# A change to a kernel

A Trainium2 kernel in raw Bass. Each change is traced through the code before it is run; then its result is given, and at the end why.

## The inputs

From the reference program:

~~~python
kernel_name = 'mk_early_fusion_d1_tok_img1024_r4_052d98'
~~~

The reference program's inputs, by name, type and shape:

~~~text
x: float32 [64, 3, 96, 96]
txt: float32 [64, 77, 256]
L0_tok_pixel_masks: float32 [4, 1, 168, 168]
L0_tok_conv_w: float32 [256, 3, 14, 14]
L0_tok_class_emb: float32 [256]
L0_tok_la_ln_q_g: float32 [256]
L0_tok_la_ln_q_b: float32 [256]
L0_tok_la_wq: float32 [256, 256]
L0_tok_la_ln_kv_g: float32 [256]
L0_tok_la_ln_kv_b: float32 [256]
L0_tok_la_wkv: float32 [256, 512]
L0_tok_la_proj_w: float32 [256, 256]
L0_tok_la_proj_b: float32 [256]
L0_tok_ga_ln_q_g: float32 [256]
L0_tok_ga_ln_q_b: float32 [256]
L0_tok_ga_wq: float32 [256, 256]
L0_tok_ga_ln_kv_g: float32 [256]
L0_tok_ga_ln_kv_b: float32 [256]
L0_tok_ga_wkv: float32 [256, 512]
L0_tok_ga_proj_w: float32 [256, 256]
L0_tok_ga_proj_b: float32 [256]
L0_tok_mod_w: float32 [256, 256]
L0_tok_mod_b: float32 [256]
L0_attn_ln_g: float32 [256]
L0_attn_ln_b: float32 [256]
L0_attn_w_qkv: float32 [256, 768]
L0_attn_b_qkv: float32 [768]
L0_attn_w_rel: float32 [16, 16]
L0_attn_w_out: float32 [256, 256]
L0_attn_b_out: float32 [256]
L0_ffn_expert_weights: float32 [2048, 2]
L0_ffn_expert_indices: int32 [2048, 2]
L0_ffn_w1_A: float32 [512, 256]
L0_ffn_w1_B: float32 [512, 1024]
L0_ffn_w2_A: float32 [512, 1024]
L0_ffn_w2_B: float32 [512, 256]
~~~

## The kernel

This version passes the check below. Parts that the changes do not touch are left out, as marked.

~~~python
from contextlib import ExitStack
import math
import numpy as np
import concourse.bass as bass
from concourse import mybir
F32, I32, U16 = mybir.dt.float32, mybir.dt.int32, mybir.dt.uint16
ALU = mybir.AluOpType
ACT = mybir.ActivationFunctionType
X = mybir.AxisListType.X
NB, CIN, IMG = 64, 3, 96
C = 256
PS, CS, WIN = 14, 3, 2
NW = CS * CS
HW = WIN * WIN
TXT, T = 77, 82
H8, DH8 = 8, 32
NH, HD = 16, 16
HG, NT = 4, 4
GW = HG * T
NE, RANK, FF, TOPK = 8, 64, 1024, 2
NTOK = 2048
NTILE = 39
# ... lines 23 to 26 left out
H_LOADS = ((0, 3), (3, 6), (6, 20), (20, 30), (30, 41))
# ... lines 28 to 39 left out
def tokenizer_block(nc, ctx, S, I, R, A, L, big, pout, cout, ident_all, banks):
# ... lines 41 to 59 left out
    def sb(name, shape, dt=F32):
        return ctx.enter_context(nc.sbuf_tensor(name, shape, dt))
# ... lines 62 to 74 left out
    early = sb("early", [128, 4 * 4 * T])
# ... lines 76 to 97 left out
    def stat_of(item):
        kind, h, k = item
# ... lines 100 to 104 left out
    def sync(sp):
        sp.dma_start(cwT[:], I["conv_rows"]).then_inc(S["conv_in"], 16)
        for k, (lo, hi) in enumerate(GROUPS):
# ... lines 108 to 138 left out
        sp.dma_start(R["slot_rows"].rearrange("(j p) c -> p j c", p=128),
                     A["xh"][:, 0, :].bitcast(U16).unsqueeze(1).to_broadcast([128, NTILE, 2 * C])).then_inc(S["rows_set"], 16)
# ... lines 141 to 148 left out
        for k, (lo, hi) in enumerate(H_LOADS[:NFIRST]):
            sp.dma_start(H[:, lo:hi, :], R["fused"][128 * lo:128 * hi, :].rearrange("(n p) c -> p n c", p=128)).then_inc(S["h_in%d" % k], 16)
# ... lines 151 to 212 left out
    def tensor(te):
# ... lines 214 to 246 left out
        def project(n):
            kind = items[n][0]
            te.wait_ge(S["xT_ready"], n + 1)
            if n >= 2:
                te.wait_ge(S["proj_read"], n - 1)
            if kind in ("kv", "q"):
                te.wait_ge(S["w_scaled"], 4)
            else:
                te.wait_ge(S["gw_scaled"], 4)
            bank = PS8[6 + n % 2]
            if kind == "lg":
                te.wait_ge(S["wgs_ready"], 2)
                for c in range(2):
                    te.matmul(bank[0:H8, C:C + 128], wgs[:, c, :], xT[:, n % 2, c, :], start=(c == 0), stop=(c == 1))
            w = {"kv": wkv, "q": wq, "gq": gwq, "lg": gwkv}[kind]
            lo = C if kind == "lg" else 0
            for c in range(2):
                mm = te.matmul(bank[:, 0:C], xT[:, n % 2, c, :], w[:, c, lo:lo + C], start=(c == 0), stop=(c == 1))
            if kind == "kv":
                h = items[n][1]
                before = [m for m in range(n % 2, n, 2) if items[m][0] == "kv" and items[m][1] == h]
                if before:
                    te.wait_ge(S["v_read"], v_count[items[before[-1]]])
                te.wait_ge(S["pe_ready"], 9 * h + 9)
                for c in range(2):
                    mm = te.matmul(PS8[n % 2][:, 0:C], xT[:, n % 2, c, :], w[:, c, C:2 * C], start=(c == 0), stop=(c == 1))
            mm.then_inc(S["proj_ps"], 1)
# ... lines 274 to 285 left out
        def quarter(k):
# ... lines 287 to 291 left out
            te.wait_ge(S["psQ_act"], 3)
# ... lines 293 to 411 left out
    def scalar(act):
        def copy_pe(n):
# ... lines 414 to 417 left out
            act.activation(pe[:, n % 9, :], PS8[n % 2][:, 0:C], ACT.Copy).then_inc(S["pe_ready"], 1)
        def copy_xT(n):
# ... lines 420 to 422 left out
            act.activation(xT[:, n % 2, :, :], PS8[2 + n % 2][:, 0:256].rearrange("p (c t) -> p c t", c=2), ACT.Copy).then_inc(S["xT_ready"], 1)
        def copy_v(n):
# ... lines 425 to 428 left out
            act.activation(kv_half[h][:, k, C:2 * C], PS8[n % 2][:, 0:C], ACT.Copy).then_inc(S["v_read"], 1)
# ... lines 430 to 432 left out
        def copy_aggT(h):
            act.wait_ge(S["tail_ps"], 7 * h + 1)
            act.activation(aggT[:], PS8[4][:, 0:256].rearrange("p (c t) -> p c t", c=2), ACT.Copy).then_inc(S["tail_act"], 1)
        def copy_loutT(h):
            act.wait_ge(S["tail_ps"], 7 * h + 3)
            act.activation(loutT[:], PS8[4][:, 0:256].rearrange("p (c t) -> p c t", c=2), ACT.Copy).then_inc(S["tail_act"], 1)
# ... lines 439 to 441 left out
        def copy_gaggT(h):
            act.wait_ge(S["tail_ps"], 7 * h + 6)
            act.activation(gaggT[:], PS8[5][:, 0:2 * HB].rearrange("p (c b) -> p c b", c=2), ACT.Copy).then_inc(S["tail_act"], 1)
        def copy_token(n):
            act.wait_ge(S["xT_done"], n + 1)
            act.activation(A["hT"][:, :, 128 * n:128 * n + 128], token_room(n).rearrange("p (c t) -> p c t", c=2),
                           ACT.Copy).then_inc(S["psQ_act"], 1)
# ... lines 449 to 452 left out
        for k, w in ((0, wq), (1, wkv)):
            for c in range(2):
                act.activation(w[:, c, :], w[:, c, :], ACT.Copy, scale=gain(k, c)).then_inc(S["w_scaled"], 1)
# ... lines 456 to 458 left out
        for n in range(10):
# ... lines 460 to 462 left out
            if n == 7:
                act.wait_ge(S["shift_ps"], 2)
                for c in range(2):
                    act.activation(gwq[:, c, :], gwq[:, c, :], ACT.Copy, scale=gain(2, c)).then_inc(S["gw_scaled"], 1)
                for c in range(2):
                    act.activation(gwkv[:, c, C:2 * C], gwkv[:, c, C:2 * C], ACT.Copy, scale=gain(3, c)).then_inc(S["gw_scaled"], 1)
# ... lines 469 to 479 left out
        for n in range(11, 22):
# ... lines 481 to 483 left out
            if n == 12:
                act.wait_ge(S["bias_ps"], 1)
                for c in range(2):
                    ins = act.activation(wqkv[:, c, :], wqkv[:, c, :], ACT.Copy, scale=cols[:, 16 + c:17 + c])
                ins.then_inc(S["wqkv_scaled"], 1)
            if n == 13:
                global_exponent(0)
            if n == 14:
                act.wait_ge(S["bias_read"], 1)
                act.activation(A["bvb"][:], cols[:, 24:26].unsqueeze(2).to_broadcast([128, 2, 128]), ACT.Copy).then_inc(S["bvb_ready"], 1)
            if n == 16:
                copy_gaggT(0)
            if n == 17:
                act.wait_ge(S["a_w_in"], 16 * 7)
                act.wait_ge(S["a_step"], 2)
                for a in range(2):
                    for t in range(2):
                        act.activation(A["qadd"][:, a, t, :], A["qrel"][:, a, :], ACT.Identity, bias=A["bown"][:, a, t:t + 1])
                        ins = act.activation(A["kadd"][:, a, t, :], A["kt0"][:, a, :], ACT.Identity, bias=A["bown"][:, a, 2 + t:3 + t],
                                             scale=A["wrel"][:, a, t, 0:1])
                ins.then_inc(S["kadd_half"], 1)
        for n in range(3):
            copy_token(n)
    def vector(v):
        def rchain(ins):
            rchain.n += 1
            ins.then_inc(S["r_step"], 1)
# ... lines 511 to 519 left out
        for e in range(NE):
            ins = v.tensor_scalar(hit[:, e, :], ec[:], float(e), None, ALU.is_equal)
        ins.then_inc(S["r_hit"], 1)
# ... lines 523 to 550 left out
        def chain(ins):
            chain.n += 1
            ins.then_inc(S["tk_step"], 1)
# ... lines 554 to 567 left out
        def normalise(n):
            kind, h, k = items[n]
# ... lines 570 to 575 left out
        def consume(n):
            kind, h, k = items[n]
# ... lines 578 to 593 left out
        def softmax_shift():
            chain(v.tensor_scalar(sc[:], sc[:], float(C) ** -0.5, None, ALU.mult))
            chain(v.tensor_reduce(sx[:], sc[:].rearrange("p n h -> p h n"), X, ALU.max))
            v.tensor_tensor(sc[:], sc[:], sx[:].unsqueeze(1).to_broadcast([128, NW, H8]), ALU.subtract).then_inc(S["sc_shifted"], 1)
# ... lines 598 to 606 left out
        def token_stats(n):
            v.wait_ge(S["h_in%d" % sum(n >= lo for lo, _ in H_LOADS[1:])], 16)
# ... lines 609 to 611 left out
        def normal_stats(n):
            v.wait_ge(S["h_in%d" % sum(n >= lo for lo, _ in H_LOADS[1:])], 16)
# ... lines 614 to 622 left out
        def read_quarter(k):
# ... lines 624 to 627 left out
            for a in range(2):
                ins = v.scalar_tensor_tensor(out=dst[:, 0, a, t, :].rearrange("p (b t) -> p b t", b=4),
# ... lines 630 to 632 left out
            ins.then_inc(S["psQ_dve"], 1)
# ... lines 634 to 648 left out
        def global_shift(h):
            s3 = sg[:].rearrange("p (w b) -> p w b", w=HW)
            chain(v.tensor_reduce(sgx[:], s3.rearrange("p w b -> p b w"), X, ALU.max))
            v.tensor_tensor(s3, s3, sgx[:].unsqueeze(1).to_broadcast([H8, HW, HB]), ALU.subtract).then_inc(S["sg_shifted"], 1)
        def global_divide(h):
# ... lines 654 to 657 left out
            v.tensor_tensor(s3, s3, sgr[:].unsqueeze(1).to_broadcast([H8, HW, HB]), ALU.mult).then_inc(S["sg_ready"], 1)
        def global_weigh(h):
            v.wait_ge(S["tail_ps"], 7 * h + 5)
            g3 = gv[:].rearrange("p (h d) -> p h d", h=H8)
            v.tensor_tensor(g3, g3, PS8[4][:, 0:H8].unsqueeze(2).to_broadcast([128, H8, DH8]), ALU.mult).then_inc(S["prodg_ready"], 1)
# ... lines 663 to 667 left out
        for k in range(4):
            v.tensor_copy(shiftb[:, k, :, :], shift(k).unsqueeze(2).to_broadcast([128, 2, 128])).then_inc(S["shiftb_ready"], 1)
# ... lines 670 to 720 left out
        for c in range(2):
            ins = v.tensor_scalar(wgs[:, c, :], wgs0[:, c, :], gain(3, c), None, ALU.mult)
        ins.then_inc(S["wgs_ready"], 1)
        mean_patch(1)
        for n in range(11, 22):
# ... lines 726 to 741 left out
            if n == 15:
# ... lines 743 to 745 left out
                v.tensor_scalar(A["ownq"][:], A["own"][:], float(HD) ** -0.5, None, ALU.mult).then_inc(S["a_step"], 1)
                global_weigh(0)
                v.wait_ge(S["a_step"], 1)
                for a in range(2):
                    v.tensor_scalar(A["bown"][:, a, 0:2], cols[:, 20:22], A["ownq"][:, a:a + 1], None, ALU.mult)
                    ins = v.tensor_scalar(A["bown"][:, a, 2:4], cols[:, 22:24], A["own"][:, a:a + 1], None, ALU.mult)
                ins.then_inc(S["a_step"], 1)
# ... lines 753 to 756 left out
            if n == 18:
                v.wait_ge(S["kadd_half"], 1)
                for a in range(2):
                    for t in range(2):
                        ins = v.scalar_tensor_tensor(out=A["kadd"][:, a, t, :], in0=A["kt1"][:, a, :], scalar=A["wrel"][:, a, t, 1:2],
                                                     in1=A["kadd"][:, a, t, :], op0=ALU.mult, op1=ALU.add)
                ins.then_inc(S["a_step"], 1)
# ... lines 764 to 777 left out
    return (sync, gpsimd, tensor, scalar, vector), {"early": early, "cwT": cwT, "wq": wq, "wkv": wkv, "gwq": gwq}
LATE = ("agg", "aggT", "loutT", "lout", "wpj", "wmod", "gwkv", "gwpj", "gv", "mod_row", "gbv_row", "cls_row", "bkv_row", "xn", "xT", "qv",
        "sc", "sx", "ssum", "rsum", "stats", "mv", "rs", "sg", "sgx", "sgs", "sgr", "sel", "gaggT", "wgs", "bs", "pe")
def late_space(room, big):
    taken = [0]
    def part(parts, *shape):
        size = math.prod(shape)
# ... lines 785 to 791 left out
    L = {"agg": part(128, C), "aggT": part(128, 2, 128), "loutT": part(128, 2, 128), "lout": part(128, 2, C),
# ... lines 793 to 801 left out
def attention_space(sb):
    QT = 4 * T
    A = {"cols": sb("cols", [128, 26]), "wqkv": sb("wqkv", [128, 2, 3 * C]), "mhalf": sb("mhalf", [128, 3]),
# ... lines 805 to 807 left out
         "qadd": sb("qadd", [128, 2, 2, T]), "kadd": sb("kadd", [128, 2, 2, T]),
         "stats": sb("a_stats", [128, 2, 6]), "mv": sb("a_mv", [128, 4, 2]), "rst": sb("a_rst", [128, 4]),
         "mv6": sb("a_mv6", [128, 6, 2]), "rst6": sb("a_rst6", [128, 6]),
         "vs": sb("vs", [128, 3, NH, 32]), "xh": sb("xh", [128, 3, C]), "hT": sb("hT", [128, 2, 1024]), "qk": sb("qk_space", [128, 2, 8 * QT])}
    A["qT"], A["kT"] = (A["qk"][:, k, :].rearrange("p (r a t n) -> p r a t n", r=2, a=2, t=2) for k in range(2))
    return A
LATE_USES = (("agg", 9), ("local", 10), ("lout", 11), ("patch", 12), ("norm", 12), ("logits", 13), ("shares", 15), ("pooled", 16), ("class", 17))
LATE_END = 18
def attention_and_experts(nc, ctx, S, I, R, A, L, W, H, pc, ident_all, out, banks, old):
    NTL = NB * T // 128
    NQ = NB // 4
    QT = 4 * T
    RH, RA, RV = 1024, 512, 3
    tiles_of = [(QT * (q + 1) - 1) // 128 for q in range(NQ)]
    turn_at = [NB * n // NTL - 9 for n in range(NTL)]
    last_of = [(128 * n + 127) // T for n in range(NTL)]
    def turned(b):
        return [n for n in range(NTL) if turn_at[n] == b]
    def projected(b):
# ... lines 827 to 833 stand in the diff
        a = lo % ring
        first = min(size, ring - a)
        return [(a, 0, first)] + ([(0, first, size - first)] if first < size else [])
    uses = [("xT", n) for n in range(3)] + [("qk", j) for j in range(4)] + [("val", 0)] + [("xT", n) for n in range(3, 6)]
    for b in range(NB + 6):
        earlier = [("turn", 4 * (b - 1) + g) for g in range(HG)] if 0 <= b - 1 < NB else []
        uses += earlier[0:1] + [("xT", n) for n in turned(b)]
        uses += [("val", n) for n in valued(b)]
        uses += [("spare", 0)] if NTL - 2 in projected(b) else []
        uses += earlier[1:2] + [("project", n) for n in projected(b)] + ([("low", 0)] if b == NB else []) + earlier[2:3]
# ... lines 844 to 846 left out
        uses += [(kind, 0) for kind, at in LATE_USES if at == b]
        uses += earlier[3:4]
    place = {use: k for k, use in enumerate(uses)}
    to_act = ("xT", "val", "project")
    by_act = {use: 1 + sum(u[0] in to_act for u in uses[:k]) for k, use in enumerate(uses) if use[0] in to_act}
    by_dve = {use: 1 + sum(u[0] == "qk" for u in uses[:k]) for k, use in enumerate(uses) if use[0] == "qk"}
    def sb(name, shape, dt=F32):
        return ctx.enter_context(nc.sbuf_tensor(name, shape, dt))
    wqkv, wout, out_row, mhalf = A["wqkv"], A["wout"], A["out_row"], A["mhalf"]
# ... lines 856 to 867 stand in the diff
    fx = old["wq"]; est = sb("e_stats", [128, 6]); emv = sb("e_mv", [128, 2, 2]); ers = sb("e_rs", [128, 2])
    psS, psQ, psO = banks[:, 0:HG, :], banks[:, HG:HG + 3, :], banks[:, HG + 3, :]
    tokens = out.rearrange("b t c -> (b t) c")
    HB = NB // 2
    fused = R["fused"].rearrange("(b t) c -> b t c", t=T)
    NF, U = FF // 128, 4
    NPAIR = (NTILE + 1) // 2
    WA, WB = W["WA"], W["WB"]
# ... lines 876 to 881 left out
    yv = old["cwT"][:, 0:4, :]
    planes = yv.rearrange("p r c -> p (r c)").bitcast(U16).rearrange("p (r k n) -> p r k n", r=4, k=4)
    fx_words = fx[:].rearrange("p r c -> p (r c)").bitcast(U16).rearrange("p (r k n l) -> p r k n l", r=2, k=2, l=2)
    turned_first, turned_next = (a[:, 0:4 * C].bitcast(U16).rearrange("p (r h k t) -> p r h k t", r=2, h=2, k=4)
                                 for a in (yv.rearrange("p r c -> p (r c)"), A["vs"][:].rearrange("p r h e -> p (r h e)")))
# ... lines 887 to 910 left out
    def sync(sp):
        def load(b):
# ... lines 913 to 920 left out
            if LATE_END <= b < LATE_END + 2:
                k = NFIRST + b - LATE_END
                lo, hi = H_LOADS[k]
                sp.dma_start(H[:, lo:hi, :], R["fused"][128 * lo:128 * hi, :].rearrange("(n p) c -> p n c", p=128)).then_inc(S["h_in%d" % k], 16)
# ... lines 925 to 928 left out
        def turn_pair(p):
            if p < 2:
                for k in range(2):
# ... lines 932 to 1010 stand in the diff
        for u in range(U):
            sp.wait_ge(S["y_sent%d" % u], 16 * len(range(u, NTILE, U)))
        rows = R["rows"][0:NTOK * TOPK, :].rearrange("(n p k) c -> p n k c", p=128, k=TOPK)
# ... lines 1014 to 1019 left out
    def gpsimd(pool):
        def weigh_windows(lo, hi):
            vals = L["kv"][:, lo:hi, C:2 * C].rearrange("p n (h d) -> p n h d", h=H8)
            pool.wait_ge(S["sc_divided"], 1)
            pool.tensor_tensor(vals, vals, L["sc"][:, lo:hi, :].unsqueeze(3).to_broadcast([128, hi - lo, H8, DH8]), ALU.mult).then_inc(S["weighed"], 1)
        def add_windows(step):
            vals = L["kv"][:, :, C:2 * C]
            pool.wait_ge(S["weighed"], 3 + step)
            if step == 0:
                ins = pool.tensor_tensor(vals[:, 0:4, :], vals[:, 0:4, :], vals[:, 4:8, :], ALU.add)
            elif step == 1:
                ins = pool.tensor_tensor(vals[:, 0:2, :], vals[:, 0:2, :], vals[:, 2:4, :], ALU.add)
            elif step == 2:
                ins = pool.tensor_tensor(vals[:, 0, :], vals[:, 0, :], vals[:, 1, :], ALU.add)
            else:
                ins = pool.tensor_tensor(L["agg"], vals[:, 0, :], vals[:, 8, :], ALU.add)
            ins.then_inc(S["weighed"], 1)
# ... lines 1037 to 1059 left out
        def add_project(n):
            pool.wait_ge(S["psQ_act"], by_act["project", n])
            pool.wait_ge(S["h_rowed"], n + 1)
            pool.tensor_tensor(H[:, n, :], H[:, n, :], po[:, n % 2, :], ALU.add).then_inc(S["res_ready"], 1)
# ... lines 1064 to 1073 left out
        def place_rows(n, k):
            if n == 0 and k == 0:
                pool.wait_ge(S["rows_set"], 16)
            pool.wait_ge(S["fx_ready"], n + 1)
            pool.indirect_dma_start(out=R["slot_rows"], out_offset=bass.IndirectOffsetOnAxis(R["slot_of"][:, TOPK * n + k:TOPK * n + k + 1], 0),
                                    in_=planes[:, n % 2, :, :].rearrange("p k n -> p (k n)"), in_offset=None).then_inc(S["fx_sent%d" % (n % 2)], 16)
# ... lines 1080 to 1086 stand in the diff
                add_windows(0)
            if b == 7:
                add_windows(1)
# ... lines 1090 to 1095 left out
            if b == 2:
                pool.wait_ge(S["r_listed"], 16 * NN)
                pool.dma_start(R["slot_entry"][:], R["list"]).then_inc(S["r_list_in"], 16)
            for n in projected(b - 1):
                add_project(n)
            for n in turned(b + 1):
                if n not in early:
# ... lines 1103 to 1114 left out
        def scatter(j):
            if j == 0:
                pool.wait_ge(S["r_list_in"], 16)
            pool.wait_ge(S["y_ready"], j // 2 + 1)
            pool.indirect_dma_start(out=R["rows"], out_offset=bass.IndirectOffsetOnAxis(R["slot_entry"][:, j:j + 1], 0),
                                    in_=yv[:, j % 4, :], in_offset=None).then_inc(S["y_sent%d" % (j % 4)], 16)
# ... lines 1121 to 1126 stand in the diff
            if k >= 3:
                before = uses[k - 3]
                if before[0] == "qk":
# ... lines 1130 to 1132 left out
                elif before[0] == "low":
# ... lines 1134 to 1152 left out
                else:
                    te.wait_ge(S["psQ_act"], by_act[before])
# ... lines 1155 to 1160 left out
        def qk(q, j):
            te.wait_ge(S["psQ_act"], by_act["xT", tiles_of[q]])
# ... lines 1163 to 1168 left out
        def val(n):
            te.wait_ge(S["psQ_act"], by_act["xT", n])
# ... lines 1171 to 1193 left out
        def weigh(b):
            te.wait_ge(S["probT_ready"], 4 * b + 4)
            te.wait_ge(S["v_in%d" % (b % 4)], 16 * v_pieces[b])
            if b == 0:
                te.wait_ge(S["proj_read"], 22)
            te.wait_ge(S["sums_copied"], b)
            for t in range(2):
# ... lines 1201 to 1212 stand in the diff
            mm.then_inc(S["project_done"], 1)
        def two_halves(use, left, right):
            free(use)
# ... lines 1216 to 1223 left out
        def late(b):
# ... lines 1225 to 1246 left out
            if b == 15:
                te.wait_ge(S["sg_ready"], 2)
                free(("shares", 0))
                te.transpose(bank(("shares", 0))[:, 0:H8], L["sg"], ident_all[0:H8, 0:H8]).then_inc(S["tail_ps"], 1)
# ... lines 1251 to 1262 left out
        def low(p):
            te.wait_ge(S["f_xT_ready"], p + 1)
            te.wait_ge(S["wa_ready"], p + 1)
            if p == 0:
                free(("low", 0))
            else:
                te.wait_ge(S["t1_ready"], p)
            if p == 1:
                te.wait_ge(S["probT_ready"], 4 * NB)
            room = bank(("low", 0)) if p == 0 else psT1
            for c in range(2):
                for h in halves(p):
                    mm = te.matmul(room[RANK * h:RANK * h + RANK, 0:128], wa[:, p % 2, h, c * RANK:c * RANK + RANK], pair_xT[:, p % 2, h, c, :],
                                   start=(c == 0), stop=(c == 1))
            mm.then_inc(S["t1_ps"], 1)
        def hidden(p):
            te.wait_ge(S["t1_ready"], p + 1)
            te.wait_ge(S["wb_ready"], p + 1)
            if p == 0:
                te.wait_ge(S["shifted"], 2 * NB)
            else:
                te.wait_ge(S["gelu_ready"], 2 * p)
            for f in range(NF):
                for h in halves(p):
                    rows = slice(RANK * h, RANK * h + RANK)
                    mm = te.matmul(psH[:, f // 4, h, f % 4 * 128:f % 4 * 128 + 128], wb[rows, p % 2, f * 128:f * 128 + 128],
                                   t1T[rows, p % 2, :], start=True, stop=True)
                if f % 4 == 3:
                    mm.then_inc(S["h_ps"], 1)
        def down(p):
            if p == 0:
                te.wait_ge(S["sums_copied"], NB)
            else:
                te.wait_ge(S["t2_ready"], p)
            for f in range(NF):
                if f % 4 == 0:
                    te.wait_ge(S["gelu_ready"], 2 * p + f // 4 + 1)
                for h in halves(p):
                    mm = te.matmul(psT2[RANK * h:RANK * h + RANK, 0:128], wa[:, p % 2, h, 128 + f * RANK:128 + f * RANK + RANK], act_hT[:, h, f, :],
                                   start=(f == 0), stop=(f == NF - 1))
            mm.then_inc(S["t2_ps"], 1)
# ... lines 1304 to 1309 stand in the diff
            for h in halves(p):
                rows = slice(RANK * h, RANK * h + RANK)
                mm = te.matmul(psU[:, h, 0:C], t2[rows, p % 2, :], wb[rows, p % 2, FF:FF + C], start=True, stop=True)
            mm.then_inc(S["y_ps"], 1)
        for b in range(NB):
            scores(b)
            if b == 0:
                val(0)
# ... lines 1318 to 1325 left out
            for n in valued(b):
                val(n)
# ... lines 1328 to 1343 left out
        low(0)
        turn(NB - 1, 2)
        turn(NB - 1, 3)
        hidden(0)
        weigh(NB - 1)
        low(1)
# ... lines 1350 to 1367 stand in the diff
            act.wait_ge(S["xT_done"], n + 1)
            gone, a = n - RH // 128, 128 * n % RH
            if gone >= 0:
                act.wait_ge(S["val_done"], gone + 1)
                act.wait_ge(S["qk_done"], 4 * ((128 * gone + 127) // QT + 1))
            act.activation(hT[:, :, a:a + 128], bank(("xT", n))[:, 0:256].rearrange("p (c t) -> p c t", c=2),
                           ACT.Copy).then_inc(S["psQ_act"], 1)
# ... lines 1375 to 1389 stand in the diff
                act.wait_ge(S["res_ready"], n - 1)
            act.activation(po[:, n % 2, :], bank(("project", n))[:, 0:C], ACT.Copy).then_inc(S["psQ_act"], 1)
        def exponent(b, half):
# ... lines 1393 to 1395 left out
        def copy_probT(b, g):
            act.wait_ge(S["turn_done"], 4 * b + g + 1)
            if g == 0 and b >= 2:
                act.wait_ge(S["weigh_done"], b - 1)
            act.activation(probT[:, b % 2, g, :, :].rearrange("p s t -> p (s t)"), bank(("turn", 4 * b + g))[0:T, 0:4 * T],
                           ACT.Copy).then_inc(S["probT_ready"], 1)
        def split(n):
# ... lines 1403 to 1405 left out
            act.activation(planes[:, n % 2, :, :].rearrange("p (k l) n -> p k l n", l=2), fx_words[:, n % 2, :, :, :].rearrange("p k n l -> p k l n"), ACT.Copy).then_inc(S["fx_ready"], 1)
        def copy_pair(p):
            n = len(halves(p))
            act.wait_ge(S["pair_turned%d" % (p % 2)], turned_pairs(p))
            if p >= 2:
                act.wait_ge(S["t1_ps"], p - 1)
            if p == 0:
                act.wait_ge(S["tok_out0"], 16 * 5)
                act.wait_ge(S["tok_out1"], 16 * 5)
            act.activation(pair_words[:, p % 2, 0:n, :, :, :].rearrange("p h c t l -> p (h c) t l"),
                           xT_planes(p)[:, 0:n, :, :].rearrange("p h (c l) t -> p (h c) t l", l=2), ACT.Copy).then_inc(S["f_xT_ready"], 1)
        def copy_t1(p):
            act.wait_ge(S["t1_ps"], p + 1)
            if p >= 2:
                act.wait_ge(S["h_ps"], 2 * (p - 1))
            if p == 0:
                act.wait_ge(S["fx_sent0"], 16 * NX // 2 * TOPK)
                act.wait_ge(S["fx_sent1"], 16 * NX // 2 * TOPK)
            room = bank(("low", 0)) if p == 0 else psT1
            act.activation(t1T[used(p), p % 2, :], room[used(p), 0:128], ACT.Copy).then_inc(S["t1_ready"], 1)
        def gelu(p, part):
            n = len(halves(p))
            act.wait_ge(S["h_ps"], 2 * p + part + 1)
            if p >= 1:
                act.wait_ge(S["t2_ps"], p)
            act.activation(act_hT[:, 0:n, 4 * part:4 * part + 4, :], psH[:, part, 0:n, :].rearrange("p h (f t) -> p h f t", f=4),
                           ACT.Gelu).then_inc(S["gelu_ready"], 1)
        def copy_y(p):
            n = len(halves(p))
            act.wait_ge(S["y_ps"], p + 1)
            if p >= 2:
                for h in range(2):
                    act.wait_ge(S["y_sent%d" % (2 * (p % 2) + h)], 16 * (p // 2))
            act.activation(yv[:, 2 * (p % 2):2 * (p % 2) + n, :], psU[:, 0:n, 0:C], ACT.Copy).then_inc(S["y_ready"], 1)
        def late(b):
# ... lines 1441 to 1443 left out
            if b == 9:
                act.wait_ge(S["tail_ps"], 8)
                act.activation(L["aggT"], bank(("agg", 0))[:, 0:256].rearrange("p (c t) -> p c t", c=2), ACT.Copy).then_inc(S["tail_act"], 1)
            if b == 11:
                act.wait_ge(S["tail_ps"], 10)
                act.activation(L["loutT"], bank(("lout", 0))[:, 0:256].rearrange("p (c t) -> p c t", c=2), ACT.Copy).then_inc(S["tail_act"], 1)
            if b == 12:
                act.wait_ge(S["xT_ps"], 23)
                act.activation(L["xT"][:, 0, :, :], bank(("norm", 0))[:, 0:256].rearrange("p (c t) -> p c t", c=2), ACT.Copy).then_inc(S["xT_ready"], 1)
# ... lines 1453 to 1455 left out
            if b == 16:
                act.wait_ge(S["tail_ps"], 13)
                act.activation(L["gaggT"], bank(("pooled", 0))[:, 0:2 * HB].rearrange("p (c b) -> p c b", c=2), ACT.Copy).then_inc(S["tail_act"], 1)
# ... lines 1459 to 1461 left out
        for b in range(NB):
# ... lines 1463 to 1487 left out
            if b in (NB - 4, NB - 2):
                copy_pair((b - NB + 4) // 2)
# ... lines 1490 to 1492 left out
        copy_t1(0)
        copy_probT(NB - 1, 2)
        copy_probT(NB - 1, 3)
        gelu(0, 0)
        copy_sums(NB - 1)
        gelu(0, 1)
        copy_t1(1)
# ... lines 1500 to 1513 stand in the diff
                copy_t1(p + 1)
# ... lines 1515 to 1520 stand in the diff
                act.wait_ge(S["yg_in%d" % (n // 2)], 16)
            act.activation(yg(n, 1), yg(n, 1), ACT.Copy,
                           scale=R["weight"][:, 2 * n + 1:2 * n + 2]).then_inc(S["second_weighed"], 1)
    def vector(v):
        def normal_stats(n):
            if n >= 4:
                v.wait_ge(S["xh_ready"], n - 3)
            v.wait_ge(S["h_in%d" % sum(n >= lo for lo, _ in H_LOADS[1:])], 16)
# ... lines 1529 to 1531 left out
        def read_qk(q, j):
# ... lines 1533 to 1536 left out
            for a in range(2):
                ins = v.scalar_tensor_tensor(out=dst[:, q % 2, a, t, :].rearrange("p (b t) -> p b t", b=4),
                                             in0=bank(("qk", 4 * q + j))[:, 0:QT].rearrange("p (b t) -> p b t", b=4),
                                             scalar=scal[:, a:a + 1], in1=add[:, a, t, :].unsqueeze(1).to_broadcast([128, 4, T]),
                                             op0=ALU.mult, op1=ALU.add)
            ins.then_inc(S["psQ_dve"], 1)
        def shift(b, half):
# ... lines 1544 to 1549 left out
            v.tensor_tensor(prob[:, b % 2, 2 * half:2 * half + 2, :, :], s4,
                            mx[:, half, :, :].unsqueeze(3).to_broadcast([T, 2, 4, T]), ALU.subtract).then_inc(S["shifted"], 1)
        def expert_stats(n):
            v.wait_ge(S["res_ready"], n + 1)
            if n >= 2:
                v.wait_ge(S["fx_normed"], n - 1)
# ... lines 1556 to 1573 stand in the diff
        def own_wa(p, owners):
            if p >= 2:
                v.wait_ge(S["t2_ps"], p - 1)
            for h, e in enumerate(owners):
                ins = v.tensor_copy(wa[:, p % 2, h, :], WA[:, bass.ds(e, 1), :].rearrange("p a c -> p (a c)"))
            ins.then_inc(S["wa_ready"], 1)
        def own_wb(p, owners):
            if p >= 2:
                v.wait_ge(S["y_ps"], p - 1)
            for h, e in enumerate(owners):
                for part in range(2):
                    ins = v.tensor_copy(wb[RANK * h:RANK * h + RANK, p % 2, 640 * part:640 * part + 640],
                                        WB[RANK * part:RANK * part + RANK, bass.ds(e, 1), :].rearrange("p a c -> p (a c)"))
            ins.then_inc(S["wb_ready"], 1)
        def copy_t2(p):
            v.wait_ge(S["t2_ps"], p + 1)
            if p >= 2:
                v.wait_ge(S["y_ps"], p - 1)
            if p == 0:
                v.wait_ge(S["fx_sent0"], 16 * NX // 2 * TOPK)
                v.wait_ge(S["fx_sent1"], 16 * NX // 2 * TOPK)
            v.tensor_copy(t2[used(p), p % 2, :], psT2[used(p), 0:128]).then_inc(S["t2_ready"], 1)
        def own_step(ins):
            own_step.n += 1
            ins.then_inc(S["late_step"], 1)
            v.wait_ge(S["late_step"], own_step.n)
        own_step.n = 0
        def late(b):
# ... lines 1602 to 1607 left out
            if b == 1:
                own_step(v.tensor_scalar(sc, sc, float(C) ** -0.5, None, ALU.mult))
                own_step(v.tensor_reduce(L["sx"], sc.rearrange("p n h -> p h n"), X, ALU.max))
                v.tensor_tensor(sc, sc, L["sx"].unsqueeze(1).to_broadcast([128, NW, H8]), ALU.subtract).then_inc(S["sc_shifted"], 1)
            if b == 2:
# ... lines 1613 to 1615 left out
                v.tensor_tensor(sc, sc, L["rsum"].unsqueeze(1).to_broadcast([128, NW, H8]), ALU.mult).then_inc(S["sc_divided"], 1)
# ... lines 1617 to 1628 left out
            if b == 13:
# ... lines 1630 to 1633 left out
                v.tensor_tensor(s3, s3, L["sgx"].unsqueeze(1).to_broadcast([H8, HW, HB]), ALU.subtract).then_inc(S["sg_shifted"], 1)
            if b == 14:
                v.wait_ge(S["tail_act"], 7)
                own_step(v.tensor_reduce(L["sgs"], s3.rearrange("p w b -> p b w"), X, ALU.add))
                own_step(v.reciprocal(L["sgr"], L["sgs"]))
                v.tensor_tensor(s3, s3, L["sgr"].unsqueeze(1).to_broadcast([H8, HW, HB]), ALU.mult).then_inc(S["sg_ready"], 1)
            if b == 15:
# ... lines 1641 to 1643 left out
                v.tensor_tensor(g3, g3, bank(("shares", 0))[:, 0:H8].unsqueeze(2).to_broadcast([128, H8, DH8]), ALU.mult).then_inc(S["prodg_ready"], 1)
# ... lines 1645 to 1647 left out
        early = [n for n in range(NTL) if turn_at[n] - 2 < 0]
        owners = {}
        for b in range(NB):
            if b == NB - 1:
# ... lines 1652 to 1662 stand in the diff
            if b == 0:
                late(0)
                read_qk(1, 0)
            if (b + 1) // 4 + 1 < NQ:
                read_qk((b + 1) // 4 + 1, (b + 1) % 4)
            if b > 0:
                late(b)
# ... lines 1670 to 1701 stand in the diff
                v.scalar_tensor_tensor(out=xg[:, k, :], in0=yg(k, 0), scalar=R["weight"][:, 2 * k:2 * k + 1],
                                       in1=xg[:, k, :], op0=ALU.mult, op1=ALU.add).then_inc(S["first_added"], 1)
# ... lines 1704 to 1707 left out
def shape_constants():
    half = HD // 2
    pos = np.arange(T, dtype=np.float64)[None, :]
    freq = np.exp(np.arange(0, HD, 2, dtype=np.float64) * (-np.log(10000.0) / HD))[:, None]
# ... lines 1712 to 1714 left out
    for a in range(2):
        for g in range(HG):
            mine, lo = 32 * g + HD * a, 32 * g + HD * (1 - a)
            own[mine:mine + HD, a] = 1.0
            qrel[lo:lo + half, a], qrel[lo + half:lo + HD, a] = sin, cos
# ... lines 1720 to 1745 left out
def relative_rows(w_rel):
    half = HD // 2
    laid = np.zeros((128, 2, 2, 2), np.float32)
    for a in range(2):
        for g in range(HG):
            for k in range(2):
                lo = 32 * g + HD * (1 - a) + half * k
                for t in range(2):
                    for par in range(2):
                        laid[lo:lo + half, a, t, par] = w_rel[par::2, 8 * t + 2 * g + a]
    return laid
def build(nc, I, out):
    with ExitStack() as ctx:
        S = Semaphores(nc, ctx)
# ... lines 1760 to 1766 stand in the diff
             "weight": ctx.enter_context(nc.sbuf_tensor("entry_weight", [128, NTOK // 128 * TOPK], F32)),
             "tile_expert": ctx.enter_context(nc.sbuf_tensor("tile_expert", [128, NSLOT], I32)),
# ... lines 1769 to 1772 left out
        with ExitStack() as front:
            def sb(name, shape, dt=F32):
                return front.enter_context(nc.sbuf_tensor(name, shape, dt))
            A = attention_space(sb)
            big = front.enter_context(nc.sbuf_tensor("big", [128, 18 * 5 * 128], F32))
# ... lines 1778 to 1781 left out
            L = late_space(room, big)
            banks = front.enter_context(nc.psum_tensor("banks", [128, 8, 512], F32))
            first, old = tokenizer_block(nc, front, S, I, R, A, L, big, pout, cout, ident_all, banks)
# ... lines 1785 to 1808 left out
def kernel(**inputs):
# ... lines 1810 to 1812 left out
    arrays, I = {}, {}
    def give(name, a):
        a = np.ascontiguousarray(a)
        arrays["in_" + name] = a
        I[name] = nc.dram_tensor("in_" + name, a.shape, mybir.dt.from_np(a.dtype), kind="ExternalInput").ap()
# ... lines 1818 to 1838 left out
~~~

## The check

Each version is built for the chip and then run in the instruction-level simulator with its race detector on. The run must end, and the outputs must be finite and agree with the reference within bounds. A version can fail by a data race, a semaphore race, a deadlock, NaN or inf, wrong values, a read of memory that it has not written, or a refusal by the build. The simulator fills memory that was never written with NaN and refuses most reads of bytes that still belong to an earlier tile. The race detector takes semaphore waits and drains, with what follows from them, as order. Queue order serves between TensorE's matmuls and transposes, except in the row-tile case below; on another engine it does not order a compute instruction's write after an earlier compute instruction's read, whatever the distance. It also counts as data races, when nothing orders them, two engines on one PSUM bank and 32-partition quadrant, reads included; two matmuls from different row tiles of one tiling mode into one bank and quadrant; and two Pool instructions in which different Q7 cores both read or both write the same 16 partitions, the cores being counted from each operand's start partition. A wait on an engine's compute instruction covers its earlier compute instructions. Most reads of SBUF or PSUM bytes last written under another tensor's name are refused, padding included.

## Change 1, to the kernel above

~~~diff
--- before.py
+++ after.py
@@ -827,7 +827,11 @@
         return [n for n in range(NTL) if last_of[n] == b - 6]
     first_of = [128 * n // T for n in range(NTL)]
     tiles_under = [range(T * b // 128, (T * b + T - 1) // 128 + 1) for b in range(NB)]
-    v_pieces = [sum(len(tiles_under[k]) for k in range(b % 4, b + 1, 4)) for b in range(NB)]
+    VROWS = 96
+    def value_parts(b):
+        whole = T * b + VROWS <= 128 * (tiles_under[b][-1] + 1)
+        return [(0, VROWS)] if whole else [(0, T - T % 16), (T - T % 16, T)]
+    v_pieces = [sum(len(value_parts(k)) for k in range(b % 4, b + 1, 4)) for b in range(NB)]
     def valued(b):
         return [n for n in range(NTL) if first_of[n] == b + 1]
     def pieces(lo, size, ring):
@@ -856,12 +860,12 @@
     wv = wqkv[:, :, 2 * C:3 * C]
     own, ownq, qadd, kadd = A["own"], A["ownq"], A["qadd"], A["kadd"]
     stats, mv, rst, xh, hT, qT, kT = A["stats"], A["mv"], A["rst"], A["xh"], A["hT"], A["qT"], A["kT"]
-    vs = A["vs"]; vv = sb("vv", [T, 4, NH, 32])
+    vs = A["vs"]; vv = sb("vv", [VROWS, 4, NH, 32])
     mx = sb("mx", [T, 2, 2, 4])
     prob_all = sb("prob", [128, 2 * HG * 4 * T])
     prob = prob_all[0:T, :].rearrange("p (r g s t) -> p r g s t", r=2, g=HG, s=4); probT = sb("probT", [T, 2, HG, 4, T])
     SLOTS, PIECE = 4, T // 2
-    sums = old["early"][:].rearrange("p (n c) -> p n c", n=SLOTS); den = sb("den", [4 * NH // 2, 2, PIECE]); share = sb("share", [128, 2, 2 * T])
+    sums = old["early"][:].rearrange("p (m k n t) -> p m k n t", m=2, k=4, n=2); den = sb("den", [4 * NH, PIECE]); share = sb("share", [128, 2, 2 * T])
     attT = old["wkv"]
     po = old["gwq"]
     NX, NN = NTOK // 128, NTOK // 128 * TOPK
@@ -932,79 +936,82 @@
                     sp.wait_ge(S["fx_sent%d" % k], 16 * NX // 2 * TOPK)
             elif p < 4:
                 sp.wait_ge(S["pair_turned%d" % (p % 2)], turned_pairs(p - 2))
-                for k in range(4):
-                    sp.wait_ge(S["v_in%d" % k], 16 * v_pieces[NB - 4 + k])
+                for n in range(NTL - RV, NTL):
+                    sp.wait_ge(S["vals_sent%d" % (n % 4)], 16 * (n // 4 + 1))
             else:
                 sp.wait_ge(S["f_xT_ready"], p - 1)
             for h in halves(p):
                 j = 2 * p + h
                 sp.dma_start_transpose(xT_planes(p)[:, h, :, :], R["slot_rows"][128 * j:128 * j + 128, :]).then_inc(S["pair_turned%d" % (p % 2)], 16)
-        def gather_den(b):
-            sp.wait_ge(S["sums_copied"], b + 1)
-            sp.dma_start(den[:, b % 2, :], sums[HD:128:32, b % SLOTS, :].rearrange("g (p i) -> g p i", i=PIECE)).then_inc(S["den_in%d" % (b % 2)], 16)
-        def send_shares(b):
-            sp.wait_ge(S["rden_ready"], b + 1)
-            if b >= 2:
-                sp.wait_ge(S["share_in%d" % (b % 2)], 16 * (b // 2))
-            sp.dma_start(R["shares"][b % 2, :].rearrange("(p i) -> p i", i=PIECE), den[:, b % 2, :]).then_inc(S["rden_out%d" % (b % 2)], 16)
-        def pack(lo, hi):
+        def gather_den(m):
+            sp.wait_ge(S["sums_copied"], 2 * m + 2)
+            sp.dma_start(den[:], sums[HD:128:32, m % 2, :, :, :].rearrange("g k n t -> g (k n t)").rearrange("g (j i) -> g j i", i=PIECE)).then_inc(S["den_in"], 16)
+        def pack(m):
+            sp.wait_ge(S["den_in"], 16 * (m + 1))
             for g in range(HG):
-                sp.dma_start(sums[32 * g + HD:32 * g + 32, lo % SLOTS:hi % SLOTS + 1, 0:2 * T],
-                             sums[32 * g:32 * g + HD, lo % SLOTS:hi % SLOTS + 1, 2 * T:4 * T]).then_inc(S["packed%d" % (lo // 2 % 2)], 16)
-        def spread_shares(b):
-            sp.wait_ge(S["rden_out%d" % (b % 2)], 16 * (b // 2 + 1))
-            if b >= 2:
-                sp.wait_ge(S["attT_ready"], b - 1)
-            sp.dma_start(share[:, b % 2, :], R["shares"][b % 2, :].rearrange("(k i) -> k i", i=2 * T).unsqueeze(1).to_broadcast([8, HD, 2 * T])
-                         ).then_inc(S["share_in%d" % (b % 2)], 16)
+                sp.dma_start(sums[32 * g + HD:32 * g + 32, m % 2, 0:2, :, :].rearrange("p k n t -> p (k n t)"),
+                             sums[32 * g:32 * g + HD, m % 2, 2:4, :, :].rearrange("p k n t -> p (k n t)")).then_inc(S["packed%d" % (m % 2)], 16)
+        def send_shares(m):
+            sp.wait_ge(S["rden_ready"], m + 1)
+            if m >= 1:
+                sp.wait_ge(S["share_in"], 16 * m)
+            sp.dma_start(R["shares"].rearrange("(p i) -> p i", i=PIECE), den[:]).then_inc(S["rden_out"], 16)
+        def spread_shares(m):
+            sp.wait_ge(S["rden_out"], 16 * (m + 1))
+            if m >= 1:
+                sp.wait_ge(S["attT_ready"], m)
+            sp.dma_start(share[:].rearrange("p c t -> p (c t)"), R["shares"].rearrange("(k i) -> k i", i=4 * T).unsqueeze(1).to_broadcast([8, HD, 4 * T])
+                         ).then_inc(S["share_in"], 16)
+        def send_values(n):
+            sp.wait_ge(S["psQ_act"], by_act["val", n])
+            sp.dma_start(R["values"][128 * n:128 * n + 128, :], vs[:, n % RV, :, :].rearrange("p h e -> p (h e)")).then_inc(S["vals_sent%d" % (n % 4)], 16)
+        def load_values(b):
+            n = tiles_under[b][-1]
+            sp.wait_ge(S["vals_sent%d" % (n % 4)], 16 * (n // 4 + 1))
+            if b >= 4:
+                sp.wait_ge(S["weigh_done"], b - 3)
+            for lo, hi in value_parts(b):
+                sp.dma_start(vv[lo:hi, b % 4, :, :].rearrange("p h e -> p (h e)"), R["values"][T * b + lo:T * b + hi, :]).then_inc(S["v_in%d" % (b % 4)], 16)
         def store(n):
             sp.wait_ge(S["res_ready"], n + 1)
             if n >= NX + 4:
                 sp.wait_ge(S["res_sent%d" % (n % 4)], 16 * (R["sent"](n) - 1))
             sp.dma_start(tokens[128 * n:128 * n + 128, :], H[:, n, :]).then_inc(S["res_sent%d" % (n % 4)], 16)
         for b in range(-1, NB):
-            if b >= 4:
-                spread_shares(b - 4)
-            if b >= 2:
-                gather_den(b - 2)
+            if b >= 0:
+                load_values(b)
+            if b >= 4 and b % 2 == 0:
+                pack(b // 2 - 2)
+                send_shares(b // 2 - 2)
+            if b >= 3 and b % 2 == 1:
+                gather_den(b // 2 - 1)
             for n in valued(b):
-                sp.wait_ge(S["psQ_act"], by_act["val", n])
-                for k in range(first_of[n], last_of[n] + 1):
-                    lo, hi = max(128 * n, T * k), min(128 * n + 128, T * k + T)
-                    if k >= 4:
-                        sp.wait_ge(S["weigh_done"], k - 3)
-                    sp.dma_start(vv[lo - T * k:hi - T * k, k % 4, :, :], vs[lo - 128 * n:hi - 128 * n, n % RV, :, :]).then_inc(S["v_in%d" % (k % 4)], 16)
-            if b >= 3:
-                send_shares(b - 3)
-                if b % 2 == 0:
-                    pack(b - 4, b - 3)
+                send_values(n)
             load(b)
             for n in projected(b - 1):
                 if n >= NX:
                     store(n)
+            if b >= 4 and b % 2 == 0:
+                spread_shares(b // 2 - 2)
             if b in (NB - 8, NB - 6, NB - 2, NB - 1):
                 turn_pair((NB - 8, NB - 6, NB - 2, NB - 1).index(b))
-        spread_shares(NB - 4)
-        send_shares(NB - 3)
-        pack(NB - 4, NB - 3)
         for n in projected(NB - 1):
             store(n)
-        gather_den(NB - 2)
-        spread_shares(NB - 3)
-        send_shares(NB - 2)
-        pack(NB - 2, NB - 2)
-        gather_den(NB - 1)
-        spread_shares(NB - 2)
-        sp.wait_ge(S["packed1"], 64 * (NB // 4))
-        send_shares(NB - 1)
-        pack(NB - 1, NB - 1)
-        spread_shares(NB - 1)
+        pack(NB // 2 - 2)
+        send_shares(NB // 2 - 2)
+        gather_den(NB // 2 - 1)
+        spread_shares(NB // 2 - 2)
+        pack(NB // 2 - 1)
+        send_shares(NB // 2 - 1)
+        spread_shares(NB // 2 - 1)
+        store(NTL - 4)
         turn_pair(4)
-        for n in range(NTL - 4, NTL - 1):
-            store(n)
-        turn_pair(5)
+        store(NTL - 3)
+        for p in range(5, 8):
+            turn_pair(p)
+        store(NTL - 2)
         store(NTL - 1)
-        for p in range(6, NPAIR):
+        for p in range(8, NPAIR):
             turn_pair(p)
         for n in range(NB * T // 128 - 4, NB * T // 128):
             sp.wait_ge(S["res_sent%d" % (n % 4)], 16 * R["sent"](n))
@@ -1080,7 +1087,7 @@
         early = [n for n in range(NTL) if turn_at[n] - 1 < 0]
         for n in early[6:]:
             prepare(n)
-        for b in range(NB + 7):
+        for b in range(NB + 4):
             if b in (3, 4, 5):
                 weigh_windows(3 * (b - 3), 3 * (b - 3) + 3)
             if b == 6:
@@ -1121,6 +1128,9 @@
         for p in range(NPAIR):
             for h in halves(p):
                 scatter(2 * p + h)
+            if p == 1:
+                add_project(NTL - 2)
+                add_project(NTL - 1)
     def tensor(te):
         def free(use):
             k = place[use]
@@ -1201,12 +1211,14 @@
                 for a in range(2):
                     for g in range(HG):
                         lo = 2 * T * a + T * t
-                        mm = te.matmul(psO[32 * g:32 * g + 32, lo:lo + T], vv[:, b % 4, 8 * t + 2 * g + a, :],
+                        mm = te.matmul(psO[32 * g:32 * g + 32, lo:lo + T], vv[0:T, b % 4, 8 * t + 2 * g + a, :],
                                        probT[:, b % 2, g, 2 * t + a, :], start=True, stop=True, tile_position=(0, 32 * g))
             mm.then_inc(S["weigh_done"], 1)
         def project(n):
-            te.wait_ge(S["attT_ready"], last_of[n] + 1)
+            te.wait_ge(S["attT_ready"], last_of[n] // 2 + 1)
             free(("project", n))
+            if n >= NTL - 2:
+                te.wait_ge(S["y_ready"], 2)
             a = 128 * n % RA
             for c in range(2):
                 mm = te.matmul(bank(("project", n))[:, 0:C], attT[:, c, a:a + 128], wout[:, c, :], start=(c == 0), stop=(c == 1))
@@ -1304,6 +1316,8 @@
         def result(p):
             te.wait_ge(S["t2_ready"], p + 1)
             if p == 0:
+                te.wait_ge(S["psQ_act"], by_act["project", NTL - 3])
+            if p == 2:
                 te.wait_ge(S["psQ_act"], by_act["project", NTL - 1])
             if p >= 1:
                 te.wait_ge(S["y_ready"], p)
@@ -1350,18 +1364,15 @@
         project(NTL - 4)
         project(NTL - 3)
         down(0)
-        hidden(1)
-        low(2)
-        down(1)
-        project(NTL - 2)
-        project(NTL - 1)
-        result(0)
-        for p in range(2, NPAIR):
+        for p in range(1, NPAIR):
             hidden(p)
             result(p - 1)
             if p + 1 < NPAIR:
                 low(p + 1)
             down(p)
+            if p == 2:
+                project(NTL - 2)
+                project(NTL - 1)
         result(NPAIR - 1)
     def scalar(act):
         def copy_xT(n):
@@ -1375,15 +1386,14 @@
         def copy_val(n):
             act.wait_ge(S["val_done"], n + 1)
             if n >= RV:
-                for k in range(first_of[n - RV], last_of[n - RV] + 1):
-                    act.wait_ge(S["v_in%d" % (k % 4)], 16 * v_pieces[k])
+                act.wait_ge(S["vals_sent%d" % ((n - RV) % 4)], 16 * ((n - RV) // 4 + 1))
             act.activation(vs[:, n % RV, :, 0:HD], bank(("val", n))[:, 0:C].rearrange("p (h d) -> p h d", h=NH),
                            ACT.Copy).then_inc(S["psQ_act"], 1)
         def copy_sums(b):
             act.wait_ge(S["weigh_done"], b + 1)
             if b >= SLOTS:
-                act.wait_ge(S["attT_ready"], b - SLOTS + 1)
-            act.activation(sums[:, b % SLOTS, :], psO[:, 0:4 * T], ACT.Copy).then_inc(S["sums_copied"], 1)
+                act.wait_ge(S["attT_ready"], b // 2 - SLOTS // 2 + 1)
+            act.activation(sums[:, b // 2 % 2, :, b % 2, :], psO[:, 0:4 * T].rearrange("p (k t) -> p k t", k=4), ACT.Copy).then_inc(S["sums_copied"], 1)
         def copy_project(n):
             act.wait_ge(S["project_done"], n + 1)
             if n >= 2:
@@ -1500,14 +1510,7 @@
         copy_project(NTL - 4)
         copy_project(NTL - 3)
         copy_pair(2)
-        gelu(1, 0)
-        gelu(1, 1)
-        copy_t1(2)
-        copy_pair(3)
-        copy_project(NTL - 2)
-        copy_project(NTL - 1)
-        copy_y(0)
-        for p in range(2, NPAIR):
+        for p in range(1, NPAIR):
             gelu(p, 0)
             gelu(p, 1)
             if p + 1 < NPAIR:
@@ -1515,6 +1518,9 @@
             copy_y(p - 1)
             if p + 2 < NPAIR:
                 copy_pair(p + 2)
+            if p == 2:
+                copy_project(NTL - 2)
+                copy_project(NTL - 1)
         copy_y(NPAIR - 1)
         for n in range(NX):
             if n % 2 == 0:
@@ -1556,18 +1562,18 @@
             v.bn_stats(est[:], H[:, n, :]).then_inc(S["e_mv_ready"], 1)
             v.wait_ge(S["e_mv_ready"], 2 * n + 1)
             v.bn_aggr(emv[:, n % 2, :], est[:]).then_inc(S["e_mv_ready"], 1)
-        def invert(b):
-            v.wait_ge(S["den_in%d" % (b % 2)], 16 * (b // 2 + 1))
-            v.reciprocal(den[:, b % 2, :], den[:, b % 2, :]).then_inc(S["rden_ready"], 1)
-        def divide(b):
-            v.wait_ge(S["share_in%d" % (b % 2)], 16 * (b // 2 + 1))
-            v.wait_ge(S["packed%d" % (b // 2 % 2)], 64 * (b // 4 + 1 + (b == NB - 1)))
-            done = (T * b + T - RA + 127) // 128
+        def invert(m):
+            v.wait_ge(S["den_in"], 16 * (m + 1))
+            v.reciprocal(den[:], den[:]).then_inc(S["rden_ready"], 1)
+        def divide(m):
+            v.wait_ge(S["share_in"], 16 * (m + 1))
+            v.wait_ge(S["packed%d" % (m % 2)], 64 * (m // 2 + 1))
+            done = (2 * T * m + 2 * T - RA + 127) // 128
             if done > 0:
                 v.wait_ge(S["project_done"], done)
-            for a, lo, size in pieces(T * b, T, RA):
-                ins = v.tensor_tensor(attT[:, :, a:a + size], sums[:, b % SLOTS, 0:2 * T].rearrange("p (c t) -> p c t", c=2)[:, :, lo:lo + size],
-                                      share[:, b % 2, :].rearrange("p (c t) -> p c t", c=2)[:, :, lo:lo + size], ALU.mult)
+            both = sums[:, m % 2, 0:2, :, :].rearrange("p c n t -> p c (n t)")
+            for a, lo, size in pieces(2 * T * m, 2 * T, RA):
+                ins = v.tensor_tensor(attT[:, :, a:a + size], both[:, :, lo:lo + size], share[:, :, lo:lo + size], ALU.mult)
             ins.then_inc(S["attT_ready"], 1)
         def experts(p):
             return [v.value_load(texp[0:1, 2 * p + h:2 * p + h + 1], min_val=0, max_val=NE - 1) for h in halves(p)]
@@ -1652,11 +1658,9 @@
                 v.wait_ge(S["f_w_in"], 32 * NE)
                 owners[0] = experts(0)
             shift(b, 0)
+            if b >= 4 and b % 2 == 0:
+                invert(b // 2 - 2)
             shift(b, 1)
-            if b >= 3:
-                invert(b - 3)
-            if b >= 5:
-                divide(b - 5)
             for n in turned(b + 2):
                 if n not in early:
                     normal_stats(n)
@@ -1670,32 +1674,27 @@
             for n in projected(b - 2):
                 if n < NX:
                     expert_stats(n)
-        invert(NB - 3)
+            if b >= 5 and b % 2 == 1:
+                divide(b // 2 - 2)
+        invert(NB // 2 - 2)
         own_wa(0, owners[0])
         owners[1] = experts(1)
-        divide(NB - 5)
         own_wb(0, owners[0])
-        divide(NB - 4)
         own_wa(1, owners[1])
-        invert(NB - 2)
-        divide(NB - 3)
+        divide(NB // 2 - 2)
         owners[2] = experts(2)
         own_wb(1, owners[1])
-        invert(NB - 1)
+        invert(NB // 2 - 1)
         copy_t2(0)
-        divide(NB - 2)
-        own_wa(2, owners[2])
-        owners[3] = experts(3)
-        copy_t2(1)
-        divide(NB - 1)
-        own_wb(2, owners[2])
-        for p in range(2, NPAIR):
+        for p in range(1, NPAIR):
             if p + 1 < NPAIR:
                 own_wa(p + 1, owners[p + 1])
                 if p + 2 < NPAIR:
                     owners[p + 2] = experts(p + 2)
                 own_wb(p + 1, owners[p + 1])
             copy_t2(p)
+            if p == 1:
+                divide(NB // 2 - 1)
         for n in range(0, NX, 2):
             v.wait_ge(S["yg_in%d" % (n // 2)], 16)
             for k in range(n, n + 2):
@@ -1760,7 +1759,8 @@
         ident_all = ctx.enter_context(nc.sbuf_tensor("ident_all", [128, 128], F32))
         R = {"list": nc.dram_tensor("slot_list", (128, NSLOT), I32, kind="Internal").ap(),
              "rows": nc.dram_tensor("entry_rows", (NTOK * TOPK + NSLOT * 128, C), F32, kind="Internal").ap(),
-             "shares": nc.dram_tensor("shares", (2, NH * T), F32, kind="Internal").ap(),
+             "shares": nc.dram_tensor("shares", (2 * NH * T,), F32, kind="Internal").ap(),
+             "values": nc.dram_tensor("value_rows", (NB * T, 32 * NH), F32, kind="Internal").ap(),
              "slot_rows": nc.dram_tensor("slot_rows", (NTILE * 128, 2 * C), U16, kind="Internal").ap(),
              "sent": lambda n: n // 4 - NTOK // 128 // 4 + 1,
              "fused": nc.dram_tensor("fused_rows", (NB * T, C), F32, kind="Internal").ap(),
~~~

### Trace

1. Hunks in order.
- `v_pieces` now counts `value_parts(b)`, either one 96-row piece or rows 0:80 and 80:82.
- `vv` grows to 96 partitions. `sums` is viewed as (m k n t) with 2 pair slots. `den` becomes a single [64, 41] buffer, where it was [32, 2, 41] with two slots.
- Sync: `gather_den`, `pack`, `send_shares` and `spread_shares` go per pair m. `send_values` and `load_values` go through DRAM `R["values"]`. The loop and the tail are reordered.
- Pool: the loop ends at NB+4, and `add_project` for tiles 39 and 40 moves after scatter pair 1.
- TensorE: `vv[0:T]`, `attT_ready` per pair, late projects after `down(2)`, and new waits in `result`.
- ScalarE: `copy_val` waits on `vals_sent`, `copy_sums` writes pair slots, and the tail is reordered.
- VectorE: `invert` and `divide` per pair, tail reordered.
- DRAM: `shares` becomes (2624,), and `values` is (5248, 512).

2. Value path, shapes. NTL = 64·82/128 = 41. At b=0 the last tile is 0 and 96 ≤ 128, so one piece is loaded. At b=1, 82+96 = 178 ≤ 256 holds, again one piece. At b=63, 5166+96 = 5262 > 5248, so the pieces are 0:80 and 80:82, ending at row 5248 exactly. A whole piece never passes the end of tile n, so every row read belongs to a sent tile. `weigh` takes `vv[0:T]`, and rows 82 to 95 are never read.

3. Is the earlier tile of a block also waited for? `load_values(b)` waits only for tile (82b+81)//128. The first tile 82b//128 is either that same tile or the last tile of b−1, whose wait sync has already passed. At b=1 tile 0 was waited for at b=0, which closes it.

4. Value semaphores. `vals_sent` is split by n%4. Tile n+4 is sent only after `copy_val(n+4)`, while ScalarE's earlier `copy_val(n+3)` waited for tile n, so one transfer per semaphore is in flight. `v_in` of b+4 is guarded by `weigh_done` b+1, and `weigh(b)` waits for the full count in `v_pieces[b]`. `turn_pair(2)` waits for tiles 38, 39 and 40 at 160, 160 and 176; tile 40 is the eleventh of its class, so the counts agree. These are the last three tiles to use the three `vs` slots.

5. Layout of the denominators. `sums` per partition is 2·4·2·82 = 1312 = 4·4·T, the size of `early`. Per group, 4·2·82 = 656 = 16·41, so 4 groups fill 64 rows of `den`. `spread_shares` splits 2624 into 8 runs of 328, each broadcast to 16 partitions. Run 2g+h reaches partitions 32g+16h on, holding k = 2h, 2h+1. `pack` moves k 2:4 to partitions 32g+16, which is the same order. The arithmetic of `divide` agrees with it.

6. Order around `sums`. `pack(m)` waits `den_in` 16(m+1), so the gather has read partitions 16::32 before they are overwritten. `copy_sums(2m+4)` waits `attT_ready` m+1, thus `divide(m)`, which waited for `packed` and `share_in`. Slot reuse holds.

7. Order around `share` and DRAM `shares`. `send_shares(m)` waits `share_in` 16m, so the earlier spread has finished reading DRAM. `spread_shares(m)` waits `attT_ready` m, so `divide(m-1)` has read `share`. Both are guarded.

8. Order around `den`, now one buffer. Accesses per m: `gather_den(m)` writes it, `invert(m)` rewrites it after `den_in`, and `send_shares(m)` reads it and raises `rden_out`. The next writer is `gather_den(m+1)`, whose only printed wait is `sp.wait_ge(S["sums_copied"], 2 * m + 2)` for its own index. Who makes it wait for `rden_out` of the previous pair?
In the loop, m=0: `gather_den(0)` at b=3. At b=4 come `pack(0)`, `send_shares(0)`, then `spread_shares(0)`, which does `sp.wait_ge(S["rden_out"], 16 * (m + 1))`. At b=5 comes `gather_den(1)`. Sync has therefore seen the read complete. A middle trip, m=15: send and spread at b=34, `gather_den(16)` at b=35; same order. Inside the loop the buffer is safe.

9. The tail. The last loop trip, b=63, issues `gather_den(30)`. Then the printed order is `pack(30)`, `send_shares(30)`, `gather_den(31)`, `spread_shares(30)`. The wait on `rden_out` 16·31 stands in `spread_shares(30)`, after `gather_den(31)` has been issued. Between the DMA that reads `den[:]` into `shares` and the DMA that writes `den[:]` from `sums`, the only wait is `sums_copied` 64.

10. Could `sums_copied` 64 imply that `send_shares(30)` has finished? It comes from `copy_sums(63)`, which waits `weigh_done` 64 and `attT_ready` 63//2−1 = 30, that is `divide(29)`. `weigh(63)` waits for probabilities, `v_in` and `sums_copied` 63, and `copy_sums(62)` also needs only `attT_ready` 30. The later `divide(30)` would need `share_in` 16·31, but nothing in this chain includes it. Nothing but `spread_shares` waits on `rden_out`. The chain gives no order.

11. Does being on one sync queue order them? The Trainium skill's DMA page says two DMAs through the same engine are not ordered, that nothing orders them across the 16 engines, and that the completion semaphore is the ordering available. The read of all 64 rows of `den` and the write of the same rows are thus unordered. The earlier tail had two slots, and it ran `spread_shares(NB - 3)` before `gather_den(NB - 1)` reused that slot; this protection has gone. This is a data race in SBUF.

12. Is the tail reached, or does it hang first? `gather_den(31)` needs `weigh(63)`, behind `hidden(0)`, which needs `own_wb(0)`. VectorE issues that before `divide(30)`, after `invert(30)`, which needs the gather of b=63. No cycle appears. In the loop, `divide(m)` at b=2m+5 needs project tiles whose last block is at most 2m−3, projected at 2m+3. `divide(31)` needs (5084−221)//128 = 37 projects, tiles 0 to 36, so the two delayed projects do not block it.

13. Late projects. They need `attT_ready` 32 from `divide(31)`, after `copy_t2(1)`; TensorE reaches them after `down(2)`. Their `y_ready` 2 comes from `copy_y(1)`, before `copy_project` on ScalarE. `turn_pair(7)` waits `f_xT_ready` 6, `copy_pair(5)`, at p=3 on ScalarE, after the projects; sync holds nothing they need by then. The bodies of `free` and `bank` are partly left out, so bank identity is not settled here.

14. Weighing. Values, shares and sums hold in the printed lines, and no hang was found. The race on `den` between `send_shares(30)` and `gather_den(31)` depends on no schedule, because no semaphore links the two; the detector should report it. In practice the gather starts later and the values may well be right, but the order is missing. The forecast is a data race in the tail.

Verdict before the run: it fails with a data race (chance of passing: 9 in 100).

### Result

The version failed with a data race.

~~~text
RaceCondition: Single-core race (core 0)
WRITE(den) without proper synchronization with prior op READ(den) that updates rden_out to 496, but this WRITE only waited on rden_out >= 480. Both are SDMA packets (numbered per (queue, engine) ring, over the whole run, in the order their producers registered them): prior is packets on HWDGE queue of SP (qSPDynamicHW) engines 0,1,2,3,4,5,6,7,8,9,10,11,12,13,14,15 (#425 on engine 0); current is packets on HWDGE queue of SP (qSPDynamicHW) engines 0,1,2,3 (#426 on engine 0): the two DMAs spray these bytes over their engines differently (or the simulator does not know which engine moves which byt [cut]
Prior Instruction I-883 :  SP DMACopy wait:S[share_in]>=480 out=[dt.float32@shares_set:[[41, 64], [1, 41]]] in=[dt.float32@den_set:[[41, 64], [1, 41]]] queue=qSPDynamicHW mode=Copy oob_is_err=True cce_op=AluOpType.bypass single_packet=False ant_dge_precooked=False  update:S[rden_out]+=16
Current Instruction I-885 :  SP DMACopy wait:S[sums_copied]>=64 out=[dt.float32@den_set:[[41, 64], [1, 1], [1, 41]]] in=[dt.float32@early_set+21648:[[41984, 4], [41, 16], [1, 41]]] queue=qSPDynamicHW mode=Copy oob_is_err=True cce_op=AluOpType.bypass single_packet=False ant_dge_precooked=False  update:S[den_in]+=16
~~~

## Trying a fix

Steps 9 to 11 found it: I-883 is `send_shares(30)`, raising `rden_out` to 496 = 16·31; I-885 is `gather_den(31)`, after only `spread_shares(29)`'s wait for 480. The message is cut inside its sentence on how the two DMAs spray these bytes. `gather_den` itself must carry the wait, covering every call order.

~~~diff
--- before.py
+++ after.py
@@ -946,4 +946,6 @@
         def gather_den(m):
             sp.wait_ge(S["sums_copied"], 2 * m + 2)
+            if m >= 1:
+                sp.wait_ge(S["rden_out"], 16 * m)
             sp.dma_start(den[:], sums[HD:128:32, m % 2, :, :, :].rearrange("g k n t -> g (k n t)").rearrange("g (j i) -> g j i", i=PIECE)).then_inc(S["den_in"], 16)
         def pack(m):
~~~

For m = 31 the wait is 496, so the read of `den` has ended before the gather writes it. It depends only on `send_shares(30)`, already issued, so no cycle arises; in the loop `spread_shares` has already met the count. No memory is added. The remaining risk is a fault behind the first one, in the reordered tail of late projects and shared PSUM banks, whose bank lines are partly left out. Chance of passing: 77 in 100.

The patched version deadlocked.

~~~text
DeadlockException: Deadlock detected!
simulate(): machine quiescent with 14 timeline(s) still parked — deadlock:
  Core 0: PL is stuck at I-2001 (TensorTensor, kernel.py:1072): h_rowed (Sem190) is 40 and must be >= 41. Everything found on this core that adds to it has run; PL I-1978 (TensorTensor, kernel.py:1068) is the last in program order.
  Core 0: ACT is stuck at I-10078 (EventSemaphore, just before kernel.py:1451): y_sent0 (Sem157) is 16 and must be >= 32. PL I-2005 (DMACopy, kernel.py:1128) would add 16, but comes 2 instructions after I-2001, where PL is stuck; 8 more instructions would add to it.
  Core 0: SP is stuck at I-953 (EventSemaphore, just before kernel.py:981): res_ready (Sem147) is 40 and must be >= 41. PL I-2001 (TensorTensor, kernel.py:1072) would add 1, but PL is stuck at it.
[cut]
~~~

### A second try, on top of the first

The first fault is gone: the race on `den` no longer shows, and a deadlock it hid does. The message is cut after the SP entry. `add_project(40)`, I-2001, waits `h_rowed` 41, but only 40 increments exist; the last, I-1978, comes from a left-out Pool line. `last_of[39]` is 62 and `last_of[40]` is 63, so `projected` gives b = 68 and 69. `range(NB + 4)` ends at b = 67. The row step of tile 40 is thus likely called through `projected(b + 1)`, at b = 68, and the change cut it off. ACT and SP wait behind Pool. One more trip must run: b = 68 calls `add_project` for `projected(67)`, which is empty because `last_of[38]` is 60. `NB + 6` would add tile 39 twice.

~~~diff
--- before.py
+++ after.py
@@ -1090,5 +1090,5 @@
         for n in early[6:]:
             prepare(n)
-        for b in range(NB + 4):
+        for b in range(NB + 5):
             if b in (3, 4, 5):
                 weigh_windows(3 * (b - 3), 3 * (b - 3) + 3)
~~~

The extra trip should bring `h_rowed` to 41, after which `add_project(40)` frees the scatters, SP's last store and ACT. Forty increments through b = 67 fit a row step one trip ahead of `projected`; that this step sits in the left-out lines of the loop is likely, not seen. The delayed additions keep their places, so none is doubled. What remains is the unrun end after the second scatter pair and the final values. Chance of passing: 86 in 100.

The patched version passed the check.

The check passed, so no fault it looks for is left in the run; the patched version was not run on a chip. The wait in `gather_den` cures the race and gives up only the overlap of the gather of pair 31 with the read of `den` for pair 30. It did not have to stand there, as the first try said: by the printed lines, calling `spread_shares(NB // 2 - 2)` before `gather_den(NB // 2 - 1)` in the tail would give the same order. `range(NB + 5)` supplies the missing increment. Which left-out call made it was a guess that the pass supports but does not show.

## Why change 1 failed

The deciding rule is the Trainium skill's, on DMA: nothing orders two DMAs across the 16 engines, so their order has to come from the completion semaphore. Within one ring, that is one queue of one engine, a later packet's write does come after an earlier packet's read. Here the message puts the read of `den` on engines 0 to 15 and the write on engines 0 to 3, so the same bytes need not move on the same ring. Before the change `den` had two slots, and the tail ran `spread_shares(NB - 3)`, with its wait for the completed read, before `gather_den(NB - 1)` reused that slot. The hazard is real on a chip, where denominators of pair 31 could be sent as shares of pair 30; whether the timing would ever expose it is not run.

The second fault follows another rule: a wait for a count can end only if that many increments are issued. Before the change the Pool loop ran to `range(NB + 7)` and raised `h_rowed` for every tile. When a loop is shortened because one of its calls moves out, the other calls of the trips removed go with it, even where the moved call still stands elsewhere.

The trace in hindsight. Steps 8 to 11 decided the first fault, and the runs bear out their conclusion. Step 11 is too broad where it counts two DMAs through the same engine as unordered: within one ring a later write follows an earlier read. Its conclusion rests on the other half, that nothing is ordered across engines. Step 10 has one false phrase, `copy_sums(62)` "also needs only `attT_ready` 30": it also waits for `weigh_done` 63. Its conclusion stands, since neither wait contains `share_in` 496.

Step 14's "no hang was found" missed a hang that the second run showed. Step 1 noted that the Pool loop ends at NB+4, but no step asked what else the removed trips did, and the lines that would tell are left out. Step 13 followed the late projects without the wait for `h_rowed` in `add_project`.

Recounted, these numbers hold: 5262 against 5248, 656 = 16·41, 37 projects for `divide(31)`. The doubt in step 14, whether values come out right regardless, stays not run. The bank identity left open in step 13 rests on omitted bodies of `free` and `bank`; the patched version keeps those project lines and passed.

To carry over. When a double-buffered DMA staging tile is cut to one slot, check the loop and the unrolled tail separately: before each DMA that rewrites the tile, look for a wait on the issuing queue, its own or through a chain of waits, that covers the full completion count of the DMA that read it; such a wait is enough, and it is not needed where both DMAs move the same bytes on the same ring. When a loop is shortened, recount every semaphore that its removed trips raised.
